# A change to a kernel

A Trainium2 kernel in raw Bass. Each change is traced through the code before it is run; then its result is given, and at the end why.

## The inputs

From the reference program:

~~~python
kernel_name = 'mk_prb_d1_jaxref_r2_76ea37'
_drawn_inputs = setup_inputs
def setup_inputs(seed: int=0):
    np.random.seed(seed)
    _w = jnp.asarray
    def _L0_attn_setup():
        import jax, jax.numpy as jnp
        import numpy as np
        HEADS = 8
        KS = 4
        ST = 2
        key = jax.random.key(seed)
        k1, k2, k3, k4 = jax.random.split(key, 4)
        B, L, C = (8, 1024, 512)
        s = C ** (-0.5)
        x = jax.random.normal(k1, (B, L, C), dtype=jnp.float32)
        w_qkv = jax.random.normal(k2, (C, 3 * C), dtype=jnp.float32) * s
        w_out = jax.random.normal(k3, (C, C), dtype=jnp.float32) * s
        b_out = jax.random.normal(k4, (C,), dtype=jnp.float32)
        return {'x': x, 'w_qkv': w_qkv, 'w_out': w_out, 'b_out': b_out}
    _L0_attn_in = _L0_attn_setup()
    def _L0_ffn_setup():
        import jax, jax.numpy as jnp
        import numpy as np
        BLOCK = 16
        _GRID = jnp.array([0.0, 0.5, 1.0, 1.5, 2.0, 3.0, 4.0, 6.0], dtype=jnp.float32)
        _MID = jnp.array([0.25, 0.75, 1.25, 1.75, 2.5, 3.5, 5.0], dtype=jnp.float32)
        def fp4_quant_dequant(x):
            shape = x.shape
            xb = x.reshape(shape[:-1] + (shape[-1] // BLOCK, BLOCK))
            scale = jnp.max(jnp.abs(xb), axis=-1, keepdims=True) / 6.0
            scale = jnp.maximum(scale, jnp.float32(1e-12))
            xn = xb / scale
            idx = jnp.searchsorted(_MID, jnp.abs(xn))
            q = _GRID[idx] * jnp.sign(xn) * scale
            return q.reshape(shape)
        def fp4_linear(x, w):
            xq = fp4_quant_dequant(x)
            wq = fp4_quant_dequant(w)
            return jnp.einsum('bsk,nk->bsn', xq, wq)
        key = jax.random.key(seed)
        k1, k2, k3, k4 = jax.random.split(key, 4)
        H, I = (512, 1408)
        x = jax.random.normal(k1, (4, 2048, H), dtype=jnp.float32)
        w_gate = jax.random.normal(k2, (I, H), dtype=jnp.float32) * 0.02
        w_up = jax.random.normal(k3, (I, H), dtype=jnp.float32) * 0.02
        w_down = jax.random.normal(k4, (H, I), dtype=jnp.float32) * 0.02
        return {'x': x, 'w_gate': w_gate, 'w_up': w_up, 'w_down': w_down}
    _L0_ffn_in = _L0_ffn_setup()
    _d = {'L0_attn_x': _L0_attn_in['x'], 'L0_attn_w_qkv': _L0_attn_in['w_qkv'], 'L0_attn_w_out': _L0_attn_in['w_out'], 'L0_attn_b_out': _L0_attn_in['b_out'], 'L0_ffn_w_gate': _L0_ffn_in['w_gate'], 'L0_ffn_w_up': _L0_ffn_in['w_up'], 'L0_ffn_w_down': _L0_ffn_in['w_down']}
    _x0 = _d['L0_attn_x']
    _d['L0_attn_x'] = jax.random.normal(jax.random.fold_in(jax.random.key(seed), 1), (8, 1024, 512), dtype=_x0.dtype)
    del _x0
    return _d
def setup_inputs(seed=0):
    import zlib
    import numpy as np
    out = dict(_drawn_inputs(seed))
    spreads = {}
    factors = {}
    for name, (base, spread) in spreads.items():
        noise = np.random.default_rng([zlib.crc32(name.encode()), seed]).standard_normal(out[name].shape)
        drawn = base * np.exp(spread * noise) if base else spread * noise
        out[name] = jnp.asarray(drawn.astype(out[name].dtype))
    for name, factor in factors.items():
        out[name] = (out[name] * factor).astype(out[name].dtype)
    return out
~~~

## The kernel

This version passes the check below. Parts that the changes do not touch are left out, as marked.

~~~python
from contextlib import ExitStack
import numpy as np
import concourse.bass as bass
from concourse import mybir
ALU = mybir.AluOpType
ACT = mybir.ActivationFunctionType
F32 = mybir.dt.float32
F16 = mybir.dt.float16
I32 = mybir.dt.int32
AX = mybir.AxisListType
P = 128
B, L, C = 8, 1024, 512
HEADS = 8
DH = C // HEADS
FF = 1408
KC = C // P
FC = FF // P
TPB = L // P
NT = B * TPB
QB = 16
XB = C // QB
HB = FF // QB
BLK = 32
WIN = 4
NWIN = L // BLK + 1
# ... lines 26 to 30 left out
W_TOP = 2.0 ** 13
QKV_GAIN = 2.0 ** -19
# ... lines 33 to 40 left out
def constants():
    t = np.arange(P) % BLK
    s = np.arange(BLK)
    pt, ps = t[:, None] // 2, s[None, :] // 2
    first = np.where((ps == pt - 1) | (ps == pt), 0.0, NEG)
    second = np.where((ps == pt) | (ps == pt + 1), 0.0, NEG)
# ... lines 47 to 53 left out
    count = np.full((P, 3), 2.0)
    count[:2, 0] = 1.0
    count[P - 2:, 2] = 1.0
    small = np.concatenate([masks.reshape(P, -1), valid.reshape(P, -1), count], 1).astype(np.float32)
    return small, np.eye(P, dtype=np.float16)
LOOP = B - 2
# ... lines 60 to 66 left out
def follow(steps, do, b, looped=False):
    for step in steps.split():
        c = b + step.count("+") - step.count("'")
        if (looped or "*" not in step) and (not isinstance(c, int) or 0 <= c < B):
            do[step[0]](c, int(step[1:].strip("+'*")))
def batches(engine, first, second, do):
# ... lines 73 to 78 left out
    follow(second, do, B - 2)
    follow(first, do, B - 1)
    follow(second, do, B - 1)
    follow(first, do, B)
def since(engine, sem, count):
    if not isinstance(count, int) or count > 0:
        engine.wait_ge(sem, count)
def attention(nc, x, w_qkv, w_out, b_out, w_gate, w_up, w_down, small, ident, part, normed, ready, late, idn, wsc):
    NQKV = 3 * C
    with ExitStack() as ctx:
        def sb(name, shape, dt=F32):
            return ctx.enter_context(nc.sbuf_tensor(name, shape, dt))
        def sem(name):
            return ctx.enter_context(nc.semaphore(name))
        space = late[:, :, :, :, :].rearrange("p u a n j -> p (u a n j)")
        sizes = [2 * KC * NQKV, 2 * KC * L, 2 * TPB * C, 2 * 4 * C]
        ends = [sum(sizes[:n]) for n in range(5)]
        wq = space[:, ends[0]:ends[1]].rearrange("p (a k n) -> p a k n", a=2, k=KC)
        xt = space[:, ends[1]:ends[2]].rearrange("p (a k n) -> p a k n", a=2, k=KC)
        xb = space[:, ends[2]:ends[3]].bitcast(F32).rearrange("p (t c) -> p t c", t=TPB)
        xn = space[:, ends[3]:ends[4]].bitcast(F32).rearrange("p (t c) -> p t c", t=4)
# ... lines 100 to 106 stand in the diff
        mv = sb("mv", [P, TPB, 2])
        st = sb("st", [P, TPB, 6])
        ln = sb("ln", [P, TPB, 3])
        xh = sb("xh", [P, 4, 2, C], F16)
        qk = sb("qk", [P, 2 * KC, L])
        v = sb("v", [P, TPB, C])
        qke = sb("qke", [P, 2 * KC, NWIN, WIN])
        ve = sb("ve", [P, C])
        sm = sb("sm", [P, 3, 2, HEADS, BLK])
        mx = sb("mx", [P, 3, 2, HEADS])
        rs = sb("rs", [P, 3, 2, HEADS])
        rv = sb("rv", [P, 3, 2, HEADS])
        pw = sb("pw", [P, HEADS, BLK])
        pt = sb("pt", [P, HEADS, P])
        ot = sb("ot", [P, KC, L])
        oe = sb("oe", [P, KC, NWIN, WIN])
        oh = sb("oh", [P, 4, 2, KC, P], F16)
        res = sb("res", [P, 4, C])
        raw = sb("raw", [P, 3, C])
        wm = sb("wm", [P, C])
        wh = sb("wh", [P, 2, C], F16)
        wt = sb("wt", [P, 2, 4, P], F16)
        bs = sb("bs", [P, 2, 4, XB])
        tops = sb("tops", [P, 9])
        wqs = qk[:, :, :].rearrange("p a b -> p (a b)")[:, 0:KC * NQKV].rearrange("p (k n) -> p k n", k=KC)
        wos = v[:, :, :].rearrange("p a b -> p (a b)")[:, 0:KC * C].rearrange("p (k n) -> p k n", k=KC)
        acc = [ctx.enter_context(nc.psum_tensor(f"acc{i}", [P, 512], F32)) for i in range(2)]
        trp = ctx.enter_context(nc.psum_tensor("trp", [P, 2, KC, P], F16))
        wtr = ctx.enter_context(nc.psum_tensor("wtr", [P, 2, 4, P], F16))
# ... lines 136 to 146 stand in the diff
        tr_done, tr_out = sem("tr_done"), sem("tr_out")
        qkv_done, qkv_out, packed = sem("qkv_done"), sem("qkv_out"), sem("packed")
        ve_in = sem("ve_in")
        s_done, masked, maxed, shifted, exped = sem("s_done"), sem("masked"), sem("maxed"), sem("shifted"), sem("exped")
        summed, inverse, weighed = sem("summed"), sem("inverse"), sem("weighed")
        scaled, p_done, p_turned = sem("scaled"), sem("p_done"), sem("p_turned")
        pv_done, o_out, o_edge, o_full, o_hi, o_lo = (sem("pv_done"), sem("o_out"), sem("o_edge"), sem("o_full"),
                                                      sem("o_hi"), sem("o_lo"))
        proj_done, biased, final = sem("proj_done"), sem("biased"), sem("final")
        pt_zero = sem("pt_zero")
        held = [sem(f"held_{e}") for e in ("dve", "pe", "pool", "sp")]
# ... lines 158 to 166 left out
        f = {n: sem(f"f_{n}") for n in ("maxima", "scales", "nudged", "inverse", "gained", "scaled", "rounder", "lifted",
# ... lines 168 to 183 left out
        def chunk(n):
            v = ot[:, :, :].rearrange("p c t -> p (c t)")
            return v[:, n % 2 * 4 * C:(n % 2 + 1) * 4 * C].rearrange("p (n k) -> p n k", n=4)
        def q_use(n):
            return 12 * (n // 8) + n % 8
        def v_use(i):
            return 12 * (i // 4) + 8 + i % 4
        @block.sync
        def _(sp):
            for q, n in per_batch.items():
                sp.sem_inc(q, n)
            for q in (*stored, *kept, *r_in, *f_in):
# ... lines 196 to 203 stand in the diff
                sp.dma_start(xb[:, i, :], x_t[b * TPB + i]).then_inc(x_in[i], 16)
            def keep(b, i):
                sp.wait_ge(xn_done, at(b, TPB, i))
                hold(sp, held[3])
                sp.dma_start(normed_t[b * TPB + i], xn[:, i % 4, :]).then_inc(kept[i % 4], 16)
            def edge_values(b, i):
                sp.wait_ge(qkv_out, at(b, QKV, v_use(i)))
                sp.wait_ge(pv_done, at(b, ATT, turn[EDGE] - ATT))
                hold(sp, held[3])
                for r in (0, 1, BLK - 2, BLK - 1):
                    n = 4
# ... lines 215 to 217 left out
                    sp.dma_start(ve[to:to + WIN * (n - 1) + 1:WIN, :],
                                 v[r:r + BLK * (n - 1) + 1:BLK, i, :]).then_inc(ve_in, 16)
            def residual(b, i):
                sp.wait_ge(stored[i % 4], 16 * at(b, 2, i // 4 - 1))
                hold(sp, held[3])
                sp.dma_start(res[:, i % 4, :], x_t[b * TPB + i]).then_inc(r_in[i % 4], 16)
            def store(b, i):
                sp.wait_ge(final, at(b, TPB, i))
                hold(sp, held[3])
                sp.dma_start(part_t[b * TPB + i], res[:, i % 4, :]).then_inc(stored[i % 4], 16)
            def load_unit(b, j):
# ... lines 229 to 233 left out
            def keep_unit(b, j):
# ... lines 235 to 237 left out
            def load_maxima(b, n):
                if isinstance(b, int) and b == 0:
# ... lines 240 to 245 left out
                        to = chunk(n)[:, 0:size, :]
                    else:
                        src = c[:, 4 * g * P:(4 * g + size) * P].rearrange("(r p) k -> p r k", p=P)
                        to = chunk(n)[:, :, 0:size * P]
                    sp.dma_start(to, src).then_inc(m_in[n % 2], 16)
            def load_ready(b, n):
                if isinstance(b, int) and b == B - 1:
                    if n == 0:
                        sp.wait_ge(qkv_done, at(b, QKV, QKV - 1))
                        for q in kept:
                            sp.wait_ge(q, 16 * at(b, 2, 1))
# ... lines 257 to 291 stand in the diff
                hold(pool, held[2])
                pool.tensor_scalar(ln[:, r, 0], mv[:, r, 1], EPS, None, ALU.add).then_inc(ln_step, 1)
                pool.wait_ge(ln_step, at(b, 4, 2 * g))
                pool.tensor_tensor(ln[:, r, 1], ln[:, r, 0], sc[:, 8:12], ALU.pow).then_inc(ln_step, 1)
                pool.wait_ge(ln_step, at(b, 4, 2 * g + 1))
                hold(pool, held[2])
                pool.tensor_scalar(ln[:, r, 2], ln[:, r, 1], XN_GAIN, None, ALU.mult).then_inc(ln_done, 1)
            def low(b, i):
                pool.wait_ge(xhi_done, at(b, TPB, i))
                pool.tensor_tensor(xh[:, i % 4, 1, :], xn[:, i % 4, :], xh[:, i % 4, 0, :],
                                   ALU.subtract).then_inc(xlo_done, 1)
            def add_bias(b, i):
                pool.wait_ge(r_in[i % 4], 16 * at(b, 2, i // 4))
                pool.tensor_tensor(res[:, i % 4, :], res[:, i % 4, :],
                                   bias[:, 1 if 0 < i < TPB - 1 else (0 if i == 0 else 2), :],
                                   ALU.add).then_inc(biased, 1)
            def shift(b, a):
                pool.wait_ge(maxed, at(b, ATT, a))
                pool.tensor_tensor(sm[:, a % 3], sm[:, a % 3], mx[:, a % 3].unsqueeze(3).to_broadcast([P, 2, HEADS, BLK]),
                                   ALU.subtract).then_inc(shifted, 1)
            def weigh(b, a):
                pool.wait_ge(weighed, at(b, ATT, a))
                pool.tensor_tensor(sm[:, a % 3], sm[:, a % 3], rv[:, a % 3].unsqueeze(3).to_broadcast([P, 2, HEADS, BLK]),
                                   ALU.mult).then_inc(scaled, 1)
# ... lines 316 to 318 left out
            def out_low(b, i):
                pool.wait_ge(o_hi, at(b, TPB, i))
                pool.tensor_tensor(oh[:, i % 4, 1], ot[:, :, i * P:(i + 1) * P], oh[:, i % 4, 0],
                                   ALU.subtract).then_inc(o_lo, 1)
            def scale_unit(b, j):
                v = raw[:, j % 3, :].rearrange("p (n q) -> p n q", q=QB)
                pool.wait_ge(f["inverse"], at(b, PER, j))
                pool.tensor_tensor(v, v, bs[:, j % 2, 2].unsqueeze(2).to_broadcast([P, XB, QB]),
                                   ALU.mult).then_inc(f["scaled"], 1)
            def value_unit(b, j):
                v = raw[:, j % 3, :].rearrange("p (n q) -> p n q", q=QB)
                pool.wait_ge(f["rounded"], at(b, PER, j))
                pool.wait_ge(f["gained"], at(b, PER, j))
                pool.tensor_tensor(v, v, bs[:, j % 2, 3].unsqueeze(2).to_broadcast([P, XB, QB]),
                                   ALU.mult).then_inc(f["valued"], 1)
            def all_tops(b, n):
                if isinstance(b, int) and b == 0:
                    for n in range(2):
                        pool.wait_ge(m_top, n + 1)
# ... lines 338 to 350 stand in the diff
            def link(ins):
# ... lines 352 to 388 stand in the diff
                dve.bn_stats(st[:, i, :], xb[:, i, :]).then_inc(stats, 1)
                dve.wait_ge(stats, at(b, TPB, i))
                hold(dve, held[0])
                dve.bn_aggr(mv[:, i, :], st[:, i, :]).then_inc(mv_done, 1)
            def mask_scores(b, a):
                kind = 1 if order[a] == EDGE else 0
                dve.wait_ge(s_done, at(b, ATT, a))
                dve.wait_ge(p_done, at(b, ATT, a - 3))
                half = HEADS // 2 * BLK
                dve.tensor_tensor(sm[:, a % 3].rearrange("p w (e h) s -> p w e (h s)", e=2),
                                  sps[:, :, 0:half].unsqueeze(1).to_broadcast([P, 2, 2, half]),
# ... lines 400 to 402 left out
                dve.tensor_reduce(mx[:, a % 3], sm[:, a % 3], AX.X, ALU.max).then_inc(maxed, 1)
            def sums(b, a):
                kind = 1 if order[a] == EDGE else 0
                dve.wait_ge(exped, at(b, ATT, a))
                dve.tensor_reduce(rs[:, a % 3], sm[:, a % 3], AX.X, ALU.add).then_inc(summed, 1)
# ... lines 408 to 410 left out
                dve.tensor_tensor(rv[:, a % 3], rs[:, a % 3], valid[:, kind], ALU.mult).then_inc(weighed, 1)
            def turn_weights(b, a):
                dve.wait_ge(p_done, at(b, ATT, a))
                dve.wait_ge(pv_done, at(b, ATT, a - 1))
                for j in range(P // BLK):
                    r = slice(j * BLK, (j + 1) * BLK)
                    last = dve.transpose(pt[r, :, r], pw[r])
                last.then_inc(p_turned, 1)
            def pack_edges(b, g):
# ... lines 420 to 423 left out
                dve.tensor_copy(qke[:, :, j, 2:4], src[:, :, :, 0:2]).then_inc(packed, 1)
                j = slice(16 * g + 1, 16 * g + 17)
                dve.tensor_copy(qke[:, :, j, 0:2], src[:, :, :, BLK - 2:BLK]).then_inc(packed, 1)
            def add_edges(b, i):
                o = ot[:, :, i * P:(i + 1) * P].rearrange("p c (j t) -> p c j t", t=BLK)
                dve.wait_ge(o_out, at(b, ATT, max(turn[i], turn[EDGE])))
                dve.tensor_tensor(o[:, :, :, 0:2], o[:, :, :, 0:2], oe[:, :, 4 * i:4 * i + 4, 2:4],
                                  ALU.add).then_inc(o_edge, 1)
                dve.tensor_tensor(o[:, :, :, BLK - 2:BLK], o[:, :, :, BLK - 2:BLK],
                                  oe[:, :, 4 * i + 1:4 * i + 5, 0:2], ALU.add).then_inc(o_full, 1)
            def finish(b, i):
                dve.wait_ge(proj_done, at(b, TPB, i))
                dve.wait_ge(biased, at(b, TPB, i))
                dve.scalar_tensor_tensor(res[:, i % 4, :], prj[:, :], sc[:, 5:6], res[:, i % 4, :],
                                         ALU.mult, ALU.add).then_inc(final, 1)
            def normalize(b, i):
# ... lines 440 to 442 left out
                dve.tensor_scalar(xn[:, i % 4, :], xb[:, i, :], mv[:, i, 0:1], ln[:, i, 2:3],
                                  ALU.subtract, ALU.mult).then_inc(xn_done, 1)
            def unit_scales(b, j):
# ... lines 446 to 448 left out
                dve.tensor_reduce(m[:, 0], raw[:, j % 3, :].rearrange("p (n q) -> p n q", q=QB), AX.X, ALU.max,
                                  apply_absolute_value=True).then_inc(f["maxima"], 1)
                dve.wait_ge(f["maxima"], at(b, PER, j))
                dve.tensor_scalar(m[:, 1], m[:, 0], 1.0 / 6.0, 1e-12, ALU.mult, ALU.max).then_inc(f["scales"], 1)
                dve.wait_ge(f["scales"], at(b, PER, j))
                dve.tensor_scalar(m[:, 2], m[:, 1], NUDGE, None, ALU.mult).then_inc(f["nudged"], 1)
                dve.tensor_scalar(m[:, 3], m[:, 1], wsc[:, 6:7] if j % 3 < 2 else wsc[:, 7:8], -SCALE_TOP,
                                  ALU.mult, ALU.mult).then_inc(f["gained"], 1)
                dve.wait_ge(f["nudged"], at(b, PER, j))
                dve.reciprocal(m[:, 2], m[:, 2]).then_inc(f["inverse"], 1)
            def round_unit(b, j):
# ... lines 460 to 463 left out
                dve.scalar_tensor_tensor(v, wm[:, :], ROUND_MIN, v, ALU.max, ALU.subtract).then_inc(f["rounded"], 1)
            def low_unit(b, j):
                dve.wait_ge(f["high"], at(b, PER, j))
                dve.tensor_tensor(wh[:, 1], raw[:, j % 3, :], wh[:, 0], ALU.subtract).then_inc(f["low"], 1)
            def maxima(b, n):
                if isinstance(b, int) and b == 0:
# ... lines 470 to 472 left out
                    dve.tensor_reduce(tops[:, n:n + 1], v, AX.XY, ALU.max, apply_absolute_value=True)\
                        .then_inc(m_done, 1)
            def unit_gains(b, n):
                if isinstance(b, int) and b == 0:
                    dve.wait_ge(m_done, 9)
                    dve.tensor_reduce(wsc[:, 0:1], tops[:, 0:6], AX.X, ALU.max).then_inc(m_top, 1)
                    dve.tensor_reduce(wsc[:, 1:2], tops[:, 6:9], AX.X, ALU.max).then_inc(m_top, 1)
                    dve.wait_ge(m_all, 2)
                    dve.tensor_scalar(wsc[:, 0:2], wsc[:, 2:4], 1.0 / 6.0, 1e-12, ALU.mult, ALU.max).then_inc(m_step, 1)
                    dve.wait_ge(m_step, 1)
                    dve.tensor_scalar(wsc[:, 2:4].bitcast(I32), wsc[:, 0:2].bitcast(I32), 0x7F800000, None,
                                      ALU.bitwise_and).then_inc(m_step, 1)
                    dve.wait_ge(m_step, 2)
                    dve.reciprocal(wsc[:, 6:8], wsc[:, 2:4]).then_inc(m_step, 1)
                    dve.tensor_scalar(wsc[:, 4:5], wsc[:, 2:3], SCALE_TOP ** -2 / XN_GAIN, None,
# ... lines 488 to 512 stand in the diff
                act.activation(xh[:, i % 4, 0, :], xn[:, i % 4, :], ACT.Copy).then_inc(xhi_done, 1)
            def turned(b, i):
                act.wait_ge(tr_done, at(b, TPB, i))
                act.wait_ge(qkv_done, at(b, QKV, v_use(i) // 12 * 12 + 11 - QKV))
                act.activation(xt[:, :, :, i * P:(i + 1) * P], trp[:, :, :, :], ACT.Copy).then_inc(tr_out, 1)
            def qk_out(b, n):
                g, c = divmod(n, 8)
                act.wait_ge(qkv_done, at(b, QKV, q_use(n)))
                act.wait_ge(s_done, at(b, ATT, turn[4 * g + 3] - ATT))
                act.wait_ge(packed, at(b, 4, 2 * g + 1 - 4))
                act.activation(qk[:, c, g * 512:(g + 1) * 512], acc[c % 2][:, :], ACT.Copy,
                               scale=QKV_GAIN).then_inc(qkv_out, 1)
            def v_out(b, i):
# ... lines 526 to 528 left out
                act.activation(v[:, i, :], acc[i % 2][:, :], ACT.Copy, scale=QKV_GAIN).then_inc(qkv_out, 1)
            def exponential(b, a):
                act.wait_ge(shifted, at(b, ATT, a))
                act.activation(sm[:, a % 3], sm[:, a % 3], ACT.Exp, scale=sc[:, 4:5]).then_inc(exped, 1)
            def attended(b, a):
                act.wait_ge(pv_done, at(b, ATT, a))
                if order[a] == EDGE:
                    act.wait_ge(o_full, at(b, TPB, -1))
                    dst, src = oe[:, :, 0:NWIN - 1, :], ops[:, :, :].rearrange("p c (n t) -> p c n t", t=WIN)
# ... lines 538 to 540 left out
                act.activation(dst, src, ACT.Copy).then_inc(o_out, 1)
            def out_high(b, i):
                act.wait_ge(o_full, at(b, TPB, i))
                act.wait_ge(o_edge, at(b, TPB, i))
                act.wait_ge(proj_done, at(b, TPB, i - 4))
                act.activation(oh[:, i % 4, 0], ot[:, :, i * P:(i + 1) * P], ACT.Copy).then_inc(o_hi, 1)
            def unit_rounder(b, j):
                act.wait_ge(f["scaled"], at(b, PER, j))
                act.wait_ge(f["rounded"], at(b, PER, j - 1))
                act.activation(wm[:, :], raw[:, j % 3, :], ACT.Abs, scale=ROUND_Y).then_inc(f["rounder"], 1)
            def high_unit(b, j):
                act.wait_ge(f["valued"], at(b, PER, j))
                act.wait_ge(f["turned"], at(b, PER, j - 1))
                act.activation(wh[:, 0], raw[:, j % 3, :], ACT.Copy).then_inc(f["high"], 1)
            def unit_out(b, j):
# ... lines 556 to 569 stand in the diff
                pe.wait_ge(xlo_done, at(b, TPB, i))
                pe.wait_ge(tr_out, at(b, TPB, i - 1))
                for part_ in range(2):
                    for k in range(KC):
                        last = pe.transpose(trp[:, part_, k, :], xh[:, i % 4, part_, k * P:(k + 1) * P], idn[:, :])
                last.then_inc(tr_done, 1)
            def three_products(out, pairs):
                n = 3 * len(pairs)
                at = 0
                for (a_hi, a_lo), (b_hi, b_lo) in pairs:
                    for lhsT, rhs in ((a_hi, b_hi), (a_hi, b_lo), (a_lo, b_hi)):
# ... lines 581 to 583 left out
            def project_qk(b, n):
# ... lines 585 to 588 left out
                three_products(acc[c % 2][:, :], [((wq[:, 0, k, cols], wq[:, 1, k, cols]),
                                                   (xt[:, 0, k, tok], xt[:, 1, k, tok]))
                                                  for k in range(KC)]).then_inc(qkv_done, 1)
            def project_v(b, i):
                pe.wait_ge(qkv_out, at(b, QKV, v_use(i) - 2))
                tok = slice(i * P, (i + 1) * P)
                three_products(acc[i % 2][:, :], [((xt[:, 0, k, tok], xt[:, 1, k, tok]),
                                                   (wq[:, 0, k, 2 * C:], wq[:, 1, k, 2 * C:]))
                                                  for k in range(KC)]).then_inc(qkv_done, 1)
            def scores(b, a):
# ... lines 599 to 605 left out
                for h in range(HEADS):
                    r = slice(DH * (h % 2), DH * (h % 2) + DH)
                    for j in range(P // BLK):
                        if tile == EDGE:
                            q = qke[r, h // 2, 8 * j:8 * j + 8, :].rearrange("p n t -> p (n t)")
                            k = qke[r, KC + h // 2, 8 * j:8 * j + 8, :].rearrange("p n t -> p (n t)")
                        else:
                            t = slice(tile * P + j * BLK, tile * P + (j + 1) * BLK)
                            q, k = qk[r, h // 2, t], qk[r, KC + h // 2, t]
# ... lines 615 to 617 left out
            def attend(b, a):
                tile = order[a]
                vals = ve[:, :] if tile == EDGE else v[:, tile, :]
# ... lines 621 to 626 left out
                for h in range(HEADS):
                    last = pe.matmul(ops[DH * (h % 2):DH * (h % 2) + DH, h // 2, :],
                                     vals[:, h * DH:(h + 1) * DH], pt[:, h % 2 * (HEADS // 2) + h // 2, :],
                                     start=True, stop=True)
                last.then_inc(pv_done, 1)
            def project_out(b, i):
                pe.wait_ge(o_lo, at(b, TPB, i))
                pe.wait_ge(final, at(b, TPB, i - 1))
                three_products(prj[:, :], [((oh[:, i % 4, 0, k], oh[:, i % 4, 1, k]),
                                                   (wo[:, 0, k], wo[:, 1, k])) for k in range(KC)]).then_inc(proj_done, 1)
            def turn_unit(b, j):
                pe.wait_ge(f["low"], at(b, PER, j))
                pe.wait_ge(f["out"], at(b, PER, j - 1))
                for a in range(2):
# ... lines 641 to 656 stand in the diff
            return ctx.enter_context(nc.sbuf_tensor(name, shape, dt))
        def sem(name):
            return ctx.enter_context(nc.semaphore(name))
        xr = sb("xr", [P, 2, C])
        xm = sb("xm", [P, C])
        xs = sb("xs", [P, 2, 4, XB])
        xg = sb("xg", [P, 2, 4])
        xh = sb("xh2", [P, 2, C], F16)
        xt = sb("xt2", [P, 2, 2, KC, P], F16)
        sg = sb("sg", [P, 2, 512])
        hv = sb("hv", [P, 2, FF])
# ... lines 668 to 672 left out
        pr = sb("pr", [P, 2, C])
        fo = sb("fo", [P, 2, C])
# ... lines 675 to 679 left out
        xq = {n: sem(f"x_{n}") for n in ("maxima", "scales", "nudged", "inverse", "top", "power", "unit", "gained",
                                         "gains", "scaled", "rounder", "lifted", "rounded", "valued", "high", "low")}
        hq = {n: sem(f"h_{n}") for n in ("maxima", "scales", "nudged", "inverse", "top", "power", "unit", "gained",
                                         "gains", "scaled", "rounder", "lifted", "rounded", "valued", "high", "low")}
# ... lines 684 to 692 left out
        def steps(engine, step):
# ... lines 694 to 700 left out
        def early(i):
            return not isinstance(i, int) or i < NT - 2
        held = [sem(f"fheld_{e}") for e in ("dve", "pe", "pool", "sp")]
        @block.sync
        def _(sp):
# ... lines 706 to 714 left out
            def step(i, k):
# ... lines 716 to 721 left out
                elif not isinstance(i, int) or i > 0:
                    store(i - 2, 1)
            steps(sp, step)
# ... lines 725 to 732 left out
        def _(pool):
            def scale(q, v, s, i):
                since(pool, q["inverse"], i + 1)
                pool.tensor_tensor(blocks(v), blocks(v), spread(s[2]), ALU.mult).then_inc(q["scaled"], 1)
            def value(q, v, s, i, count=None):
                since(pool, q["rounded"], i + 1 if count is None else count)
                pool.tensor_tensor(blocks(v), blocks(v), spread(s[3]), ALU.mult).then_inc(q["valued"], 1)
            def low(q, v, h, i):
                since(pool, q["high"], i + 1)
                pool.tensor_tensor(h[:, 1], v, h[:, 0], ALU.subtract).then_inc(q["low"], 1)
            def xsc(k):
                return [xs[:, k, n, :] for n in range(4)]
            def scale_hidden(t, k, n):
                lo, size = PARTS[n]
                scale(hq, hv[:, k, lo:lo + size], [hs[:, m, lo // QB:(lo + size) // QB] for m in range(4)], t * 2 + n)
            hsc = [hs[:, n, :] for n in range(4)]
            for i in (0, 1):
                scale(xq, xr[:, i, :], xsc(i), i)
# ... lines 751 to 753 left out
            def step(i, k):
# ... lines 755 to 757 left out
                if early(i):
                    scale(xq, xr[:, k, :], xsc(k), t + 2)
# ... lines 760 to 763 left out
                if not (isinstance(i, int) and t == NT - 1):
                    scale_hidden(t + 1, 1 - k, 0)
            steps(pool, step)
        @block.vector
        def _(dve):
            def block_scales(q, v, s, least, i):
                dve.tensor_reduce(s[0], blocks(v), AX.X, ALU.max, apply_absolute_value=True).then_inc(q["maxima"], 1)
                since(dve, q["maxima"], i + 1)
                dve.tensor_scalar(s[1], s[0], 1.0 / 6.0, least, ALU.mult, ALU.max).then_inc(q["scales"], 1)
                since(dve, q["scales"], i + 1)
                dve.tensor_scalar(s[2], s[1], NUDGE, None, ALU.mult).then_inc(q["nudged"], 1)
                since(dve, q["nudged"], i + 1)
                dve.reciprocal(s[2], s[2]).then_inc(q["inverse"], 1)
            def row_gain(q, s, g, gain, i):
                dve.tensor_reduce(g[:, 0:1], s[1], AX.X, ALU.max).then_inc(q["top"], 1)
# ... lines 779 to 783 left out
                dve.tensor_tensor(g[:, 3:4], g[:, 1:2], gain, ALU.mult).then_inc(q["gains"], 1)
                since(dve, q["unit"], i + 1)
                dve.tensor_scalar(s[3], s[1], g[:, 2:3], -SCALE_TOP, ALU.mult, ALU.mult).then_inc(q["gained"], 1)
            def rounded(q, v, m, i):
# ... lines 788 to 790 left out
                dve.scalar_tensor_tensor(v, m, ROUND_MIN, v, ALU.max, ALU.subtract).then_inc(q["rounded"], 1)
# ... lines 792 to 806 left out
            def hidden(t, k, f):
# ... lines 808 to 810 left out
                dve.scalar_tensor_tensor(hv[:, k, lo:lo + n], acc[2 * u + 1][:, 0:n], xg[:, k, 3:4], sg[:, u, 0:n],
                                         ALU.mult, ALU.mult).then_inc(h_done, 1)
            def finish(i, k):
# ... lines 814 to 816 left out
                dve.scalar_tensor_tensor(fo[:, k, :], dps[k][:, :], hg[:, k, 3:4], pr[:, k, :],
                                         ALU.mult, ALU.add).then_inc(final, 1)
# ... lines 819 to 825 left out
            def step(i, k):
                t = i + k
                last = isinstance(i, int) and t == NT - 1
# ... lines 829 to 836 left out
                elif not isinstance(i, int) or i > 0:
# ... lines 838 to 845 left out
            steps(dve, step)
            finish(NT - 2, 1)
        @block.scalar
        def _(act):
            def rounder(q, v, m, i):
                since(act, q["scaled"], i + 1)
                act.activation(m, v, ACT.Abs, scale=ROUND_Y).then_inc(q["rounder"], 1)
# ... lines 853 to 855 left out
            def high(q, v, h, i):
                since(act, q["valued"], i + 1)
                act.activation(h[:, 0], v, ACT.Copy).then_inc(q["high"], 1)
            def silu(i, k, f):
# ... lines 860 to 862 left out
                act.activation(sg[:, u, 0:n], acc[2 * u][:, 0:n], ACT.Silu, scale=xg[:, k, 3:4]).then_inc(silu_done, 1)
            def x_out_(i, k):
                since(act, x_turned, i + 1)
                act.activation(xt[:, k].rearrange("p a b c -> p (a b) c"), trp[0][:, :, :], ACT.Copy).then_inc(x_out, 1)
            def h_out_(i, n):
                lo, m = TURNS[n]
                since(act, h_turned, i * 3 + (n + 1))
                act.activation(ht[:, lo:lo + m, :], trp[(1 + n) % 2][:, 0:m, :], ACT.Copy).then_inc(h_out, 1)
# ... lines 871 to 879 left out
            def step(i, k):
# ... lines 881 to 885 left out
                last = isinstance(i, int) and t == NT - 1
# ... lines 887 to 901 left out
            steps(act, step)
        @block.tensor
        def _(pe):
            def turn_x(i, k):
                since(pe, xq["low"], i + 1)
                for a in range(2):
                    for c in range(KC):
                        last = pe.transpose(trp[0][:, a * KC + c, :], xh[:, a, c * P:(c + 1) * P], idn[:, :])
                last.then_inc(x_turned, 1)
            def turn_h(i, n):
                lo, m = TURNS[n]
                since(pe, hq["low"], i + 1)
                if n == 1:
                    since(pe, x_out, i + 2 if not (isinstance(i, int) and i > NT - 2) else NT)
# ... lines 916 to 921 left out
            def gate_up(t, k, f):
# ... lines 923 to 927 left out
                for c in range(KC):
# ... lines 929 to 935 left out
                    pe.matmul(g, x_lo, g_hi, start=False, stop=(c == KC - 1))
                    last = pe.matmul(w, x_lo, u_hi, start=False, stop=(c == KC - 1))
# ... lines 938 to 954 left out
            def step(i, k):
                t = i + k
                last = isinstance(i, int) and t == NT - 1
# ... lines 958 to 966 left out
            steps(pe, step)
def build(nc, x, w_qkv, w_out, b_out, w_gate, w_up, w_down, small, ident, out):
    part = nc.dram_tensor("attended", (B * L, C), F32).ap()
    normed = nc.dram_tensor("normed", (B * L, C), F32).ap()
    ready = nc.dram_tensor("ready", (UNITS, P, 2, 4, P), F16).ap()
    with (nc.sbuf_tensor("late", [P, UNITS, 2, 4, P], F16) as late, nc.sbuf_tensor("idn", [P, P], F16) as idn,
          nc.sbuf_tensor("wsc", [P, 8], F32) as wsc):
        attention(nc, x, w_qkv, w_out, b_out, w_gate, w_up, w_down, small, ident, part, normed, ready, late, idn, wsc)
        feed_forward(nc, normed, part, late, idn, wsc, out)
_INS = ["L0_attn_x", "L0_attn_w_qkv", "L0_attn_w_out", "L0_attn_b_out", "L0_ffn_w_gate", "L0_ffn_w_up", "L0_ffn_w_down"]
def kernel(**inputs):
# ... lines 978 to 985 left out
    out = nc.dram_tensor("out", (B, L, C), F32, kind="ExternalOutput").ap()
# ... lines 987 to 989 left out
~~~

## The check

Each version is built for the chip and then run in the instruction-level simulator with its race detector on. The run must end, and the outputs must be finite and agree with the reference within bounds. A version can fail by a data race, a semaphore race, a deadlock, NaN or inf, wrong values, a read of memory that it has not written, or a refusal by the build. The simulator fills memory that was never written with NaN and refuses most reads of bytes that still belong to an earlier tile. The race detector takes semaphore waits and drains, with what follows from them, as order. Queue order serves between TensorE's matmuls and transposes, except in the row-tile case below; on another engine it does not order a compute instruction's write after an earlier compute instruction's read, whatever the distance. It also counts as data races, when nothing orders them, two engines on one PSUM bank and 32-partition quadrant, reads included; two matmuls from different row tiles of one tiling mode into one bank and quadrant; and two Pool instructions in which different Q7 cores both read or both write the same 16 partitions, the cores being counted from each operand's start partition. A wait on an engine's compute instruction covers its earlier compute instructions. Most reads of SBUF or PSUM bytes last written under another tensor's name are refused, padding included.

## Change 1, to the kernel above

~~~diff
--- before.py
+++ after.py
@@ -100,7 +100,7 @@
         wo = sb("wo", [P, 2, KC, C], F16)
         cst = sb("cst", [P, NSMALL])
         bias = sb("bias", [P, 3, C])
-        sc = sb("sc", [P, 16])
+        sc = sb("sc", [P, 20])
         mask = cst[:, 0:4 * BLK].rearrange("p (v w s) -> p v w s", v=2, w=2)
         valid = cst[:, 4 * BLK:4 * BLK + 4 * HEADS].rearrange("p (v w h) -> p v w h", v=2, w=2)
         count = cst[:, NSMALL - 3:NSMALL]
@@ -136,11 +136,11 @@
         prj = ctx.enter_context(nc.psum_tensor("prj", [P, 512], F32))
         sps = ctx.enter_context(nc.psum_tensor("sps", [P, 2, 512], F32))
         ops = ctx.enter_context(nc.psum_tensor("ops", [P, KC, P], F32))
-        w_in, o_in, c_in, b_in = sem("w_in"), sem("o_in"), sem("c_in"), sem("b_in")
+        w_in, o_in, c_in, b_in = [sem(f"w_in{k}") for k in range(KC)], sem("o_in"), sem("c_in"), sem("b_in")
         w_max, w_all, setup, w_hi, w_ready = sem("w_max"), sem("w_all"), sem("setup"), sem("w_hi"), sem("w_ready")
         e_zero, ve_zero, half_set, bias_set, gains = (sem("e_zero"), sem("ve_zero"), sem("half_set"),
                                                       sem("bias_set"), sem("gains"))
-        wq_gained, wo_gained = sem("wq_gained"), sem("wo_gained")
+        wq_max = sem("wq_max")
         x_in = [sem(f"x_in{i}") for i in range(TPB)]
         stats, mv_done, ln_step, ln_done = sem("stats"), sem("mv_done"), sem("ln_step"), sem("ln_done")
         xn_done, xhi_done, xlo_done = sem("xn_done"), sem("xhi_done"), sem("xlo_done")
@@ -196,8 +196,6 @@
                 sp.sem_inc(q, 16 * 2)
             for q in x_in:
                 sp.sem_inc(q, 16)
-            sp.dma_start(wqs, w_qkv.rearrange("(k p) n -> p k n", p=P)).then_inc(w_in, 16)
-            sp.dma_start(wos, w_out.rearrange("(k p) n -> p k n", p=P)).then_inc(o_in, 16)
             def load(b, i):
                 sp.wait_ge(xn_done, at(b, TPB, i - TPB))
                 hold(sp, held[3])
@@ -257,35 +255,37 @@
                         sp.wait_ge(f_kept, at(LOOP - 1, 16 * PER, 16 * PER - 1))
                     u = slice(3 * n, 3 * n + 3)
                     sp.dma_start(late[:, u], ready[u].rearrange("u p a n j -> p u a n j")).then_inc(late_in, 16)
-            sp.wait_ge(e_zero, 2)
-            sp.dma_start(ve[0:2, :], oe[0:2, :, :, :].rearrange("p a b c -> p (a b c)")[:, 0:C]).then_inc(ve_zero, 16)
+            def first_edge(b, n):
+                if isinstance(b, int) and b == 0:
+                    sp.wait_ge(e_zero, 2)
+                    sp.dma_start(ve[0:2, :], oe[0:2, :, :, :].rearrange("p a b c -> p (a b c)")[:, 0:C])\
+                        .then_inc(ve_zero, 16)
             batches(sp,
                     "l0+ l1+ l2+ l3+ s3' r6' S3'* s4' r7' Z6' Z7' S4'* s5' r0 Z8' Z9' k0+ k1+ k2+ k3+ S5'* s6' r1 Z10' "
                     "e4 s7' r2 e5 e6",
                     "L0* l4+ l5+ l6+ l7+ L1* r3 e7 L2* Z0 Z1 k4+ k5+ k6+ k7+ M0+ M1+ M2+ M3+ M4+ M5+ M6+ M7+ M8+ "
-                    "S0* L3* e0+ e1+ S1* s0 r4 Z2 Z3 L4* s1 e2+ S2* s2 r5 Z4 Z5 e3+ L5*",
+                    "W2+ S0* L3* e0+ e1+ S1* s0 r4 Z2 Z3 L4* s1 e2+ S2* s2 r5 Z4 Z5 e3+ L5*",
                     {"l": load, "k": keep, "e": edge_values, "r": residual, "s": store,
-                     "L": load_unit, "S": keep_unit, "M": load_maxima, "Z": load_ready})
+                     "L": load_unit, "S": keep_unit, "M": load_maxima, "Z": load_ready,
+                     "W": first_edge})
             sp.wait_ge(late_in, 16 * UNITS // 3)
             for q in (*stored, *kept):
                 sp.wait_ge(q, 16 * at(B - 1, 2, 1))
             sp.wait_ge(ve_in, at(B - 1, 16 * 4 * TPB, 16 * 4 * TPB - 1))
         @block.gpsimd
         def _(pool):
-            steps = [0]
-            def link(ins):
-                steps[0] += 1
-                ins.then_inc(w_all, 1)
-                pool.wait_ge(w_all, steps[0])
             pool.dma_start(cst[:, :], small).then_inc(c_in, 16)
             pool.dma_start(idn[:, :], ident).then_inc(c_in, 16)
             for n in range(3):
                 pool.dma_start(bias[:, n, :], b_out.rearrange("(a n) -> a n", a=1).to_broadcast([P, C]))\
                     .then_inc(b_in, 16)
-            pool.wait_ge(w_max, 1)
-            link(pool.partition_all_reduce(sc[:, 1:2], sc[:, 0:1], P, bass.bass_isa.ReduceOp.max))
-            pool.wait_ge(w_max, 2)
-            link(pool.partition_all_reduce(sc[:, 3:4], sc[:, 2:3], P, bass.bass_isa.ReduceOp.max))
+            def all_max(b, n):
+                if isinstance(b, int) and b == 0:
+                    pool.wait_ge(w_max, n)
+                    pool.partition_all_reduce(sc[:, 2 * n - 1:2 * n], sc[:, 2 * n - 2:2 * n - 1], P,
+                                              bass.bass_isa.ReduceOp.max).then_inc(w_all, 1)
+                    if n == 2:
+                        pool.wait_ge(bias_set, 3)
             def root(b, g):
                 r = slice(4 * g, 4 * g + 4)
                 pool.wait_ge(mv_done, at(b, TPB, 4 * g + 3))
@@ -338,13 +338,12 @@
                         pool.partition_all_reduce(wsc[:, 2 + n:3 + n], wsc[:, n:n + 1], P,
                                                   bass.bass_isa.ReduceOp.max).then_inc(m_all, 1)
             pool.wait_ge(half_set, 1)
-            pool.wait_ge(bias_set, 3)
             batches(pool,
-                    "o5' s0 w0 X4'* b5' V5'* o6' s1 w1 X5'* b6' r0+ o7' s2 l0+ l1+ w2 l2+ l3+ b7' s3 w3 b0",
-                    "s4 w4 b1 V0* s5 w5 X0* b2 r1+ V1* s6 l4+ l5+ w6 o0 X1* o1 l6+ l7+ V2* T0+ s7 o2 o3 w7 X2* b3 V3* "
+                    "o5' s0 w0 X4'* b5' V5'* o6' s1 w1 X5'* b6' r0+ W1+ o7' s2 l0+ l1+ w2 l2+ l3+ b7' s3 w3 b0",
+                    "s4 w4 b1 V0* s5 w5 X0* b2 r1+ V1* s6 l4+ l5+ w6 o0 X1* o1 l6+ l7+ V2* W2+ T0+ s7 o2 o3 w7 X2* b3 V3* "
                     "s8 w8 b4 X3* o4 V4*",
                     {"r": root, "l": low, "b": add_bias, "s": shift, "w": weigh, "o": out_low,
-                     "V": scale_unit, "X": value_unit, "T": all_tops})
+                     "V": scale_unit, "X": value_unit, "T": all_tops, "W": all_max})
         @block.vector
         def _(dve):
             steps = [0]
@@ -352,37 +351,52 @@
                 steps[0] += 1
                 ins.then_inc(setup, 1)
                 dve.wait_ge(setup, steps[0])
-            dve.wait_ge(w_in, 16)
-            dve.tensor_reduce(sc[:, 0:1], wqs, AX.XY, ALU.max, apply_absolute_value=True).then_inc(w_max, 1)
-            dve.wait_ge(o_in, 16)
-            dve.tensor_reduce(sc[:, 2:3], wos, AX.XY, ALU.max, apply_absolute_value=True).then_inc(w_max, 1)
             dve.memset(sc[:, 8:12], -0.5).then_inc(half_set, 1)
-            dve.memset(pt[:, :, :], 0.0).then_inc(pt_zero, 1)
-            dve.memset(qke[:, :, :, :], 0.0).then_inc(e_zero, 1)
-            dve.memset(oe[:, :, :, :], 0.0).then_inc(e_zero, 1)
-            dve.wait_ge(c_in, 32)
-            dve.wait_ge(b_in, 48)
-            for n in range(3):
-                dve.tensor_scalar(bias[:, n, :], bias[:, n, :], count[:, n:n + 1], None, ALU.mult).then_inc(bias_set, 1)
-            for n in (1, 3):
+            def weight_gain(n):
                 dve.wait_ge(w_all, (n + 1) // 2)
                 link(dve.tensor_scalar(sc[:, n:n + 1], sc[:, n:n + 1], 1e-30, None, ALU.max))
                 link(dve.tensor_scalar(sc[:, 11 + n:12 + n].bitcast(I32), sc[:, n:n + 1].bitcast(I32),
                                        0x7F800000, None, ALU.bitwise_and))
                 link(dve.reciprocal(sc[:, n:n + 1], sc[:, 11 + n:12 + n]))
                 link(dve.tensor_scalar(sc[:, n:n + 1], sc[:, n:n + 1], W_TOP, None, ALU.mult))
-            link(dve.tensor_tensor(sc[:, 4:5], sc[:, 12:13], sc[:, 12:13], ALU.mult))
-            link(dve.tensor_scalar(sc[:, 4:5], sc[:, 4:5], 2.0 ** -8 * C ** -0.5, None, ALU.mult))
-            link(dve.tensor_tensor(sc[:, 5:6], sc[:, 12:13], sc[:, 14:15], ALU.mult))
-            dve.tensor_scalar(sc[:, 5:6], sc[:, 5:6], 2.0 ** -4 / W_TOP, None, ALU.mult).then_inc(gains, 1)
-            for k in range(KC):
-                dve.tensor_scalar(wqs[:, k], wqs[:, k], sc[:, 1:2], None, ALU.mult).then_inc(wq_gained, 1)
-                dve.tensor_scalar(wos[:, k], wos[:, k], sc[:, 3:4], None, ALU.mult).then_inc(wo_gained, 1)
-            for k in range(KC):
-                dve.wait_ge(w_hi, 2 * k + 1)
-                dve.tensor_tensor(wq[:, 1, k], wqs[:, k], wq[:, 0, k], ALU.subtract).then_inc(w_ready, 1)
-                dve.wait_ge(w_hi, 2 * k + 2)
-                dve.tensor_tensor(wo[:, 1, k], wos[:, k], wo[:, 0, k], ALU.subtract).then_inc(w_ready, 1)
+            def weights(b, n):
+                if not isinstance(b, int) or b != 0:
+                    return
+                if n == 0:
+                    for k in range(KC):
+                        dve.wait_ge(w_in[k], 16)
+                        dve.tensor_reduce(sc[:, 16 + k:17 + k], wqs[:, k], AX.X, ALU.max,
+                                          apply_absolute_value=True).then_inc(wq_max, 1)
+                    dve.wait_ge(wq_max, KC)
+                    dve.tensor_reduce(sc[:, 0:1], sc[:, 16:20], AX.X, ALU.max).then_inc(w_max, 1)
+                if n == 1:
+                    weight_gain(1)
+                    dve.tensor_tensor(sc[:, 4:5], sc[:, 12:13], sc[:, 12:13], ALU.mult).then_inc(gains, 1)
+                    dve.wait_ge(gains, 1)
+                    dve.tensor_scalar(sc[:, 4:5], sc[:, 4:5], 2.0 ** -8 * C ** -0.5, None, ALU.mult).then_inc(gains, 1)
+                    for k in range(KC):
+                        dve.wait_ge(w_hi, k + 1)
+                        dve.scalar_tensor_tensor(wq[:, 1, k], wqs[:, k], sc[:, 1:2], wq[:, 0, k],
+                                                 ALU.mult, ALU.subtract).then_inc(w_ready, 1)
+                if n == 2:
+                    dve.wait_ge(o_in, 16)
+                    dve.tensor_reduce(sc[:, 2:3], wos, AX.XY, ALU.max, apply_absolute_value=True).then_inc(w_max, 1)
+                    dve.memset(pt[:, :, :], 0.0).then_inc(pt_zero, 1)
+                    dve.memset(qke[:, :, :, :], 0.0).then_inc(e_zero, 1)
+                    dve.memset(oe[:, :, :, :], 0.0).then_inc(e_zero, 1)
+                    dve.wait_ge(c_in, 32)
+                    dve.wait_ge(b_in, 48)
+                    for m in range(3):
+                        dve.tensor_scalar(bias[:, m, :], bias[:, m, :], count[:, m:m + 1], None,
+                                          ALU.mult).then_inc(bias_set, 1)
+                    weight_gain(3)
+                    link(dve.tensor_tensor(sc[:, 5:6], sc[:, 12:13], sc[:, 14:15], ALU.mult))
+                    dve.tensor_scalar(sc[:, 5:6], sc[:, 5:6], 2.0 ** -4 / W_TOP, None, ALU.mult).then_inc(gains, 1)
+                    dve.wait_ge(w_hi, KC + 1)
+                    dve.scalar_tensor_tensor(wo[:, 1], wos, sc[:, 3:4], wo[:, 0],
+                                             ALU.mult, ALU.subtract).then_inc(w_ready, 1)
+                    dve.wait_ge(gains, 3)
+                    dve.wait_ge(pt_zero, 1)
             def statistics(b, i):
                 dve.wait_ge(x_in[i], 16 * at(b, 1, 0))
                 dve.wait_ge(xn_done, at(b, TPB, i - TPB))
@@ -488,25 +502,29 @@
                                       ALU.mult).then_inc(m_step, 1)
                     dve.tensor_scalar(wsc[:, 5:6], wsc[:, 3:4], SCALE_TOP ** -2, None, ALU.mult).then_inc(m_step, 1)
                     dve.wait_ge(m_step, 5)
-            dve.wait_ge(gains, 1)
-            dve.wait_ge(pt_zero, 1)
             batches(dve,
-                    "f3' m0 w8' O3'* u0 f4' R4'* d6' A5'* m1 w0 O4'* t0+ t1+ u1 f5' R5'* t2+ t3+ d7' "
-                    "m2 w1 O5'* n0+ n1+ u2 f6' n2+ n3+ m3 w2 g1 u3 f7'",
+                    "f3' m0 w8' O3'* u0 f4' R4'* d6' A5'* m1 w0 O4'* t0+ t1+ u1 f5' R5'* t2+ t3+ W0+ d7' "
+                    "m2 w1 O5'* n0+ n1+ u2 f6' n2+ n3+ W1+ m3 w2 g1 u3 f7'",
                     "m4 w3 u4 A0* m5 w4 t4+ t5+ u5 R0* t6+ t7+ A1* m6 w5 O0* n4+ n5+ u6 d0 R1* d1 n6+ n7+ A2* "
-                    "M0+ M1+ M2+ M3+ M4+ M5+ M6+ M7+ M8+ G0+ m7 w6 O1* d2 d3 g0+ u7 f0 R2* A3* "
+                    "W2+ M0+ M1+ M2+ M3+ M4+ M5+ M6+ M7+ M8+ G0+ m7 w6 O1* d2 d3 g0+ u7 f0 R2* A3* "
                     "m8 w7 f1 O2* u8 d4 f2 R3* d5 A4*",
                     {"t": statistics, "n": normalize, "m": mask_scores, "u": sums, "w": turn_weights, "g": pack_edges,
                      "d": add_edges, "f": finish, "A": unit_scales, "R": round_unit, "O": low_unit,
-                     "M": maxima, "G": unit_gains})
+                     "M": maxima, "G": unit_gains, "W": weights})
         @block.scalar
         def _(act):
-            act.wait_ge(w_in, 16)
             for k in range(KC):
-                act.wait_ge(wq_gained, k + 1)
-                act.activation(wq[:, 0, k], wqs[:, k], ACT.Copy).then_inc(w_hi, 1)
-                act.wait_ge(wo_gained, k + 1)
-                act.activation(wo[:, 0, k], wos[:, k], ACT.Copy).then_inc(w_hi, 1)
+                act.dma_start(wqs[:, k], w_qkv[k * P:(k + 1) * P, :]).then_inc(w_in[k], 16)
+            act.dma_start(wos, w_out.rearrange("(k p) n -> p k n", p=P)).then_inc(o_in, 16)
+            def weights_high(b, n):
+                if isinstance(b, int) and b == 0:
+                    act.wait_ge(setup, 4 * n)
+                    if n == 1:
+                        for k in range(KC):
+                            act.activation(wq[:, 0, k], wqs[:, k], ACT.Copy, scale=sc[:, 1:2]).then_inc(w_hi, 1)
+                    else:
+                        act.activation(wo[:, 0], wos, ACT.Copy, scale=sc[:, 3:4]).then_inc(w_hi, 1)
+                    act.wait_ge(gains, 1 + n)
             def high(b, i):
                 act.wait_ge(xn_done, at(b, TPB, i))
                 act.wait_ge(tr_done, at(b, TPB, i - 4))
@@ -556,14 +574,13 @@
                 act.wait_ge(f["turned"], at(b, PER, j))
                 act.wait_ge(f_kept, at(b, 16 * PER, 16 * j - 1))
                 act.activation(wt[:, :, :, :], wtr[:, :, :, :], ACT.Copy).then_inc(f["out"], 1)
-            act.wait_ge(gains, 1)
             batches(act,
                     "h5' o7' e0 q8 T3'* q9 q10 H4'* B5'* h6' o8' e1 q11 T4'* q12 q13 H5'* "
-                    "h7' o0 x0+ e2 x1+ q14 T5'* q15 x2+ x3+ r0+ v4 o1 e3 r1+ v5 r2+ v6 r3+ v7",
-                    "o2 e4 q0+ q1+ q2+ q3+ B0* o3 e5 q4+ q5+ H0* B1* o4 e6 x4+ x5+ h0 q6+ T0* h1 q7+ x6+ x7+ v0+ H1* B2* "
+                    "h7' o0 x0+ e2 x1+ q14 T5'* q15 x2+ x3+ W1+ r0+ v4 o1 e3 r1+ v5 r2+ v6 r3+ v7",
+                    "o2 e4 q0+ q1+ q2+ q3+ B0* o3 e5 q4+ q5+ H0* B1* o4 e6 x4+ x5+ h0 q6+ T0* h1 q7+ x6+ x7+ v0+ H1* B2* W2+ "
                     "o5 e7 h2 h3 T1* v1+ H2* r4+ B3* o6 e8 v2+ r5+ r6+ h4 v3+ T2* H3* r7+ B4*",
                     {"x": high, "r": turned, "q": qk_out, "v": v_out, "e": exponential, "o": attended, "h": out_high,
-                     "B": unit_rounder, "H": high_unit, "T": unit_out})
+                     "B": unit_rounder, "H": high_unit, "T": unit_out, "W": weights_high})
         @block.tensor
         def _(pe):
             def turn_rows(b, i):
@@ -641,16 +658,19 @@
                     for n in range(4):
                         last = pe.transpose(wtr[:, a, n, :], wh[:, a, n * P:(n + 1) * P], idn[:, :])
                 last.then_inc(f["turned"], 1)
-            pe.wait_ge(w_ready, 2 * KC)
+            def weights_ready(b, n):
+                if isinstance(b, int) and b == 0:
+                    pe.wait_ge(w_ready, KC + n - 1)
+                    if n == 2:
+                        pe.wait_ge(ve_zero, 16)
             pe.wait_ge(c_in, 32)
-            pe.wait_ge(ve_zero, 16)
             batches(pe,
                     "s0 a7' p4' q8 T3'* q9 q10 s1 a8' p5' q11 T4'* q12 q13 s2 a0 p6' q14 T5'* q15 t0+ v4 "
                     "s3 a1 p7' t1+ v5 t2+ v6 t3+ v7",
-                    "s4 a2 q0+ q1+ q2+ q3+ s5 a3 q4+ q5+ s6 a4 q6+ T0* q7+ v0+ s7 a5 p0 T1* v1+ p1 t4+ "
-                    "s8 a6 v2+ t5+ p2 t6+ v3+ T2* p3 t7+",
+                    "s4 a2 W1+ q0+ q1+ q2+ q3+ s5 a3 q4+ q5+ s6 a4 q6+ T0* q7+ v0+ s7 a5 p0 T1* v1+ p1 t4+ "
+                    "s8 a6 v2+ t5+ p2 t6+ v3+ T2* p3 t7+ W2+",
                     {"t": turn_rows, "q": project_qk, "v": project_v, "s": scores, "a": attend, "p": project_out,
-                     "T": turn_unit})
+                     "T": turn_unit, "W": weights_ready})
 def feed_forward(nc, normed, part, late, idn, wsc, out):
     with ExitStack() as ctx:
         def sb(name, shape, dt=F32):
~~~

### Trace

1. The diff, hunk by hunk:
- `sc` grows from 16 to 20 columns.
- `w_in` becomes four semaphores. `wq_gained` and `wo_gained` go, and `wq_max` comes.
- SP loses the loads of `wqs` and `wos`.
- SP's `ve` zero DMA becomes step `W2+` (`first_edge`).
- Pool: the two all-reduces become `W1+` and `W2+` (`all_max`), and `bias_set` is waited for in `W2+`.
- DVE: setup becomes `W0+`, `W1+`, `W2+` (`weights`). The gain is fused into `scalar_tensor_tensor`.
- ACT issues the weight DMAs and gets `weights_high` at `W1+` and `W2+`.
- PE: the waits become `W1+` before `q0+` and `W2+` at the end of the second list.

2. Which trips run the new steps? `follow` computes `c = b + step.count("+") - ...` and keeps 0 <= c < B. A `+` step is batch 0 when b = -1, and the `W` bodies act only for the int 0. The head of `batches` is left out. Since batch 0's `t0+` and `q0+` can run only at b = -1, the `W+` steps run there too, each once. Steps with no `+` are skipped in that trip.

3. Does the first half make progress? DVE runs t0..t3, then W0, which waits for `w_in[k]`, writes `sc[:, 16+k]`, waits `wq_max` 4, and raises `w_max` to 1. Pool runs r0 (`mv_done`, supplied by t0..t3), then W1 on `w_max` 1, giving `w_all` 1. DVE n0..n3 need `ln_done` from r0. DVE W1 then links four times, so `setup` is 4. ACT W1 waits `setup` 4 (4 * n) and raises `w_hi` to 4. DVE raises `gains` to 1, waits for it, then raises it to 2, and ACT waits for 2. DVE has issued both before its first `w_hi` wait. No cycle here.

4. Are the `wqs` bytes safe? `wqs` is the first 4 * 1536 = 6144 floats of `qk`, which is planes 0..5. ACT `q0+` writes `qk[:, 0, 0:512]`. PE q0 follows PE's wait on `w_ready` 4, which DVE raises after its last read of `wqs`. ACT `qk_out` waits `qkv_done`. That chain orders the overwrite after the reads, so this alias is closed.

5. Does the second half make progress? DVE W2 raises `w_max` to 2, and Pool W2 follows l7. l7 needs ACT x7, which waits on nothing in W2. DVE `weight_gain(3)` waits `w_all` 2, then brings `setup` to 8. ACT W2 waits 4 * 2 = 8, raises `w_hi` to 5 and waits `gains` 3. DVE waits `w_hi` 5 after raising `gains` to 3. PE W2 waits `w_ready` 5 and `ve_zero` 16. SP W2 needs `e_zero` 2, which DVE raises before waiting on anything of SP's. On the printed lines no deadlock appears.

6. Are the `wos` bytes safe in the same way? `wos` is `v` flattened, `[:, 0:KC * C]`, so 2048 of 4096 floats: exactly `v[:, 0]` to `v[:, 3]`. ACT's second list reads `... q7+ x6+ x7+ v0+ H1* B2* W2+ ... v1+ ... v2+ ... v3+`. At b = -1 ACT therefore runs `v_out(0, 0)`, that is `act.activation(v[:, i, :], acc[i % 2][:, :], ...)` with i = 0, before `weights_high(0, 2)`. This write covers `wos[:, 0]`.

7. Is that write held back until `wos` has been consumed? Its producer, PE `v0+`, sits before PE `W2+`; PE has then waited only for `w_ready` 4, all of them `wq` increments. Lines 526 to 528 at the head of `v_out` are left out, but the diff does not touch them. Even a wait there could not put ACT's own later `W2+` ahead of `v0+`.

8. What does DVE read meanwhile? After n7, W2 waits `o_in` 16 and runs `dve.tensor_reduce(sc[:, 2:3], wos, AX.XY, ...)`, reading `v[:, 0]`. ACT x7 waits `xn_done` 8, which n7 supplies and which precedes the reduce. It therefore orders n7 before `v0+` but says nothing of the reduce. In the other direction, DVE waits on nothing that ACT's `v0+` increments before the reduce (`qkv_out` is not waited there). The reduce and the `v0+` write touch the same SBUF bytes on two engines with no printed order.

9. A second pair does not depend on v0. DVE's `scalar_tensor_tensor(wo[:, 1], wos, sc[:, 3:4], wo[:, 0], ...)` runs after `w_hi` 5. ACT, after raising that and waiting `gains` 3, proceeds to `v1+` and writes `v[:, 1]`. `gains` 3 is raised before this DVE read, and ACT never waits `w_ready` 5. PE v1 also precedes PE `W2+`, so `qkv_done` gives no order. `v2+` and `v3+` overwrite `wos[:, 2]` and `wos[:, 3]` similarly. The engines have separate streams and synchronize only through semaphores, as the Trainium skill's architecture overview states, so list position across ACT and DVE orders nothing.

10. Values: ACT W2 reads `wos[:, 0]` after `v0+` has replaced it, so `wo[:, 0, 0]` would be built from V values of batch 0. The projection would be wrong for every batch. That is a consequence of the same misplacement.

11. Remaining places. `sc[:, 16:20]` is written by four reduces before `wq_max` 4. `sc[:, 12]` and `sc[:, 14]` are written by links for n = 1 and 3. `half_set` covers columns 8..11 before Pool's power. `bias` is scaled under `c_in` and `b_in`, and Pool waits `bias_set` 3 before `b0`. `qke` and `oe` are zeroed before `g0+` on DVE. The operand `wo[:, 1]` and `wos` are both [P, 4, 512] in SBUF, legal for DVE. ACT's DMAs are HWDGE copies with one semaphore each. These close.

12. Ranking: the unordered `wos` reads on DVE against ACT's `v0+` and `v1+` writes come first, on the bytes of `v[:, 0:4]`, and the race detector needs no particular timing for them. The corrupted output weights would follow as wrong values. The forecast is a data race on `v`/`wos`.

Verdict before the run: it fails with a data race (chance of passing: 3 in 100).

### Result

The version failed with a data race.

~~~text
RaceCondition: Single-core race (core 0)
WRITE(v) without proper synchronization with prior op READ(v) which is DVE instruction #41, but this WRITE is only synchronized with DVE instructions through #40.
Prior Instruction I-1590 : DVE TensorReduce wait:S[o_in]>=16 out=[dt.float32@sc_set+2:[[20, 128], [1, 1]]] in=[dt.float32@v_set:[[4096, 128], [512, 4], [1, 512]]] op=AluOpType.max axis=AxisListType.XY apply_absolute_value=True  update:S[w_max]++1
Current Instruction I-2777 : ACT Activation wait:S[ve_in]>=64 out=[dt.float32@v_set:[[4096, 128], [1, 512]]] in=[dt.float32@acc0_set:[[512, 128], [1, 512]], 0, 0.0000019073486328125, 0] func=ActivationFunctionType.Copy  update:S[qkv_out]++1
~~~

## Trying a fix

Step 8 found this fault: the prior READ is DVE instruction #41, the `wos` reduce into `sc[:, 2:3]`; the WRITE is ACT's `v_out(0, 0)`, synchronized only through #40. `wos` needs planes untouched until W2: `v[:, 4]` to `v[:, 7]`, which also cures step 9's pairs.

~~~diff
--- before.py
+++ after.py
@@ -130,5 +130,5 @@
         tops = sb("tops", [P, 9])
         wqs = qk[:, :, :].rearrange("p a b -> p (a b)")[:, 0:KC * NQKV].rearrange("p (k n) -> p k n", k=KC)
-        wos = v[:, :, :].rearrange("p a b -> p (a b)")[:, 0:KC * C].rearrange("p (k n) -> p k n", k=KC)
+        wos = v[:, :, :].rearrange("p a b -> p (a b)")[:, KC * C:2 * KC * C].rearrange("p (k n) -> p k n", k=KC)
         acc = [ctx.enter_context(nc.psum_tensor(f"acc{i}", [P, 512], F32)) for i in range(2)]
         trp = ctx.enter_context(nc.psum_tensor("trp", [P, 2, KC, P], F16))
~~~

Floats 2048 to 4095 are the last four planes of `v`, so no space is added. Batch 0 first writes them at `v4`, after PE's `W2+` has waited for `w_ready` 5, raised by DVE's last `wos` read; `qkv_done` carries that order to ACT, its own earlier read included. No wait changes, so no new cycle arises. The remaining risk is a second fault among the moved setup steps or in left-out lines; the printed counts close. Chance of passing: 88 in 100.

The patched version passed the check.

The pass confirms that the move to `v[:, 4]` to `v[:, 7]` removes the race and that no second fault shows in the simulator; the patched version was not run on a chip. It cures the fault: the values staged in `wos` stay intact until DVE's last read. It adds no wait and gives up no printed part of the change. The `wqs` alias needs no like move, because PE's `W1+` stands before `q0+`.

## Why change 1 failed

The rule, from the check and the message, is that a write on one engine needs semaphore waits or drains that order it after another engine's earlier read of the same bytes.

In the starting kernel `pe.wait_ge(w_ready, 2 * KC)` stood before all batches. Every `v_out` followed it through `qkv_done`.

A chip would be harmed: ACT's stream overwrites `v[:, 0]` before it builds `wo[:, 0]` from `wos`, and the skill states that engines synchronize only through semaphores.

The trace in hindsight. The forecast was right. Step 8 decided it, with steps 6 and 7 supplying the 2048-float alias and PE's `w_ready` 4.

Step 5 is false in saying DVE raises `e_zero` "before waiting on anything of SP's". `statistics` waits `x_in[i]`, filled by SP's loads, before `W2+`. Those loads precede SP's `W2+`, so there is still no cycle. Step 8's count `xn_done` 8 rests on the left-out `at`. SP's opening `sem_inc` lines and the message's `ve_in` 64 on a batch 0 write point to 16, with n7 still the supplier and the order unchanged.

Step 2 rested on the left-out head of `batches`, and step 7 on the left-out head of `v_out`. The fix's claim that PE's `W2+` comes before batch 0's `v4` rests on that head of `batches` too. The message shows a wait for `ve_in` on that write, and that its waits together did not order the reduce. The pairs in step 9 and the wrong values in step 10 were not shown by a run of their own. The patched version has neither, because `wos` left `v[:, 0]` to `v[:, 3]`.

To carry over. When setup work on a buffer aliased to another is moved from before the pipeline into its steps, find the first pipeline write to those bytes on every engine, and check that semaphore waits or drains order it after every setup read of them on another engine.
